# A change to a kernel

A Trainium2 kernel in raw Bass. Each change is traced through the code before it is run; then its result is given, and at the end why.

## The inputs

The reference program's inputs, by name, type and shape:

~~~text
x: float32 [8, 128, 256]
ctx_2048: float32 [8, 128, 256]
mask_Bx1x2048_fk1: float32 [8, 1, 256]
mask_BxS2_bk0: bool [8, 128]
L0_xattn_Wq: float32 [128, 128]
L0_xattn_bq: float32 [128]
L0_xattn_Wk: float32 [128, 128]
L0_xattn_bk: float32 [128]
L0_xattn_Wv: float32 [128, 128]
L0_xattn_bv: float32 [128]
L0_ffn_gate_w: float32 [256, 8]
L0_ffn_gate_b: float32 [8]
L0_ffn_w1: float32 [8, 256, 1024]
L0_ffn_b1: float32 [8, 1024]
L0_ffn_w2: float32 [8, 1024, 256]
L0_ffn_b2: float32 [8, 256]
L1_xattn_context_lens: int32 [1]
L1_xattn_Wq: float32 [256, 256]
L1_xattn_bq: float32 [256]
L1_xattn_gq: float32 [256]
L1_xattn_Wk: float32 [256, 256]
L1_xattn_bk: float32 [256]
L1_xattn_gk: float32 [256]
L1_xattn_Wv: float32 [256, 256]
L1_xattn_bv: float32 [256]
L1_xattn_Wk_img: float32 [256, 256]
L1_xattn_bk_img: float32 [256]
L1_xattn_gk_img: float32 [256]
L1_xattn_Wv_img: float32 [256, 256]
L1_xattn_bv_img: float32 [256]
L1_xattn_Wo: float32 [256, 256]
L1_xattn_bo: float32 [256]
L1_ffn_W1: float32 [1024, 256]
L1_ffn_b1: float32 [1024]
L1_ffn_W2: float32 [256, 1024]
L1_ffn_b2: float32 [256]
L1_ffn_s_act1: float32 [1]
L1_ffn_s_act2: float32 [1]
L2_xattn_Wq: float32 [256, 2048]
L2_xattn_Wk: float32 [256, 2048]
L2_xattn_Wv: float32 [256, 2048]
L2_xattn_Wo: float32 [2048, 256]
L2_ffn_W: float32 [256, 256]
L2_ffn_b: float32 [256]
L2_ffn_lora_A: float32 [8, 16, 256]
L2_ffn_lora_B: float32 [8, 256, 16]
L2_ffn_gate_w: float32 [8, 256]
L2_ffn_gate_b: float32 [8]
L3_ffn_attn_norm_w: float32 [256]
L3_ffn_q_w: float32 [2048, 256]
L3_ffn_k_w: float32 [512, 256]
L3_ffn_v_w: float32 [512, 256]
L3_ffn_o_w: float32 [256, 2048]
L3_ffn_q_norm_w: float32 [128]
L3_ffn_k_norm_w: float32 [128]
L3_ffn_ffn_norm_w: float32 [256]
L3_ffn_gate_w: float32 [8, 256]
L3_ffn_wg: float32 [8, 176, 256]
L3_ffn_wu: float32 [8, 176, 256]
L3_ffn_wd: float32 [8, 256, 176]
~~~

## The kernel

This version passes the check below. Parts that the changes do not touch are left out, as marked.

~~~python
from contextlib import ExitStack
import numpy as np
import concourse.bass as bass
from concourse import mybir
F32 = mybir.dt.float32
BF16 = mybir.dt.bfloat16
U8 = mybir.dt.uint8
U32 = mybir.dt.uint32
I32 = mybir.dt.int32
ALU = mybir.AluOpType
ACT = mybir.ActivationFunctionType
AX = mybir.AxisListType
B, T, D = 8, 128, 256
NT = B * T
KD = D // 128
# ... lines 16 to 19 left out
FC = F0 // 128
# ... lines 21 to 25 left out
LN_FIRST = B
class Arena:
    def __init__(self, base):
        self.base, self.at = base, 0
    def view(self, shape, dtype=F32):
        n = int(np.prod(shape[1:]))
        words = {F32: n, BF16: (n + 1) // 2, U8: (n + 3) // 4}[dtype]
        assert self.at + words <= self.base.shape[1], (self.at + words, self.base.shape)
        flat = self.base[0:shape[0], self.at:self.at + words]
        self.at += words
        if dtype != F32:
            flat = flat.bitcast(dtype)
        if len(shape) == 2:
            return flat
        names = "abcdef"[:len(shape) - 1]
        return flat.rearrange(f"p ({' '.join(names)}) -> p {' '.join(names)}",
                              **dict(zip(names, shape[1:])))
def rows(ap, n=128):
    return ap.broadcast_to([n, ap.shape[-1]])
def build(nc, x, ctx, ctxT, mask, maskT, kvmask, a_wqT, a_wkT, a_wvT, a_bq, a_bk, a_bv, a_sel,
# ... lines 46 to 50 left out
    with ex:
# ... lines 52 to 55 left out
        P = ex.enter_context(nc.psum_tensor("P", [128, 8, 512], F32))
        X = sb("X", [128, B, D])
        XN = sb("XN", [128, B, D])
        XNT = sb("XNT", [128, KD, NT + T])
        CX = sb("CX", [128, B, D])
        CT = sb("CT", [128, KD, NT + T])
        idf = sb("idf", [128, 128])
# ... lines 63 to 70 left out
        big2 = sb("big2", [128, 10240])
        big3 = sb("big3", [128, 10800])
# ... lines 73 to 76 left out
        ln_st, ln_mv, ln_ve, ln_rs, xn_ready = map(
            sem, ("ln_st", "ln_mv", "ln_ve", "ln_rs", "xn_ready"))
        tb_pe, tb_ev = sem("tb_pe"), sem("tb_ev")
# ... lines 80 to 93 left out
        def ln_apply(dve, call, u, b):
            dve.wait_ge(ln_rs, call + 1)
            dve.tensor_scalar(XN[:, b, :], X[:, b, :], lmv[:, u, 0:1], lrs[:, u, :],
                              ALU.subtract, ALU.mult).then_inc(xn_ready, 1)
        def ln_rsqrt(pool, call, u):
            pool.wait_ge(ln_ve, call + 1)
            pool.tensor_tensor(lrs[:, u, :], lve[:, u, :], mhalf[:, 0:1], ALU.pow).then_inc(ln_rs, 1)
        def transposes_pe(pe, s, src):
            for b in range(B):
                pe.wait_ge(xn_ready, B * s + b + 1)
                if B * (s - 1) + b >= 2:
                    pe.wait_ge(tb_ev, B * (s - 1) + b - 1)
                for k in range(KD):
                    t = pe.transpose(P[:, b % 2, k * 128:k * 128 + 128],
                                     src[:, b, k * 128:k * 128 + 128], idf[:, :])
                t.then_inc(tb_pe, 1)
        def transposes_act(act, s):
            for b in range(B):
                act.wait_ge(tb_pe, B * (s - 1) + b + 1)
                act.activation(XNT[:, :, b * T:b * T + T],
                               P[:, b % 2, 0:256].rearrange("p (k t) -> p k t", k=KD),
                               ACT.Copy).then_inc(tb_ev, 1)
        a2, a3 = Arena(big2), Arena(big3)
        third = Arena(big1)
        third.at = 8192
# ... lines 119 to 155 left out
        a_ldv, a_qb, a_ve, a_ab, a_free = map(sem, ("a_ldv", "a_qb", "a_ve", "a_ab", "a_free"))
        def s0_loads(sp):
# ... lines 158 to 165 left out
            sp.dma_start(idf[:, :], ident).then_inc(ld_id, 16)
# ... lines 167 to 217 left out
        def s0_pe(pe):
            def project(n):
                pe.wait_ge(xn_ready, n + 1)
# ... lines 221 to 402 left out
        def s0_act(act):
# ... lines 404 to 411 left out
            def values(n):
# ... lines 413 to 415 left out
                act.activation(Vt.rearrange("p c d -> p (c d)"), P[:, 6, 0:256], ACT.Copy).then_inc(a_ve, 1)
# ... lines 417 to 423 left out
            def take_sums(m):
# ... lines 425 to 427 left out
                act.activation(AB.rearrange("p s t -> p (s t)"), P[:, 4, :], ACT.Copy).then_inc(a_ab, 1)
# ... lines 429 to 546 left out
        (b_ld, b_lg, b_lgT, b_lt, b_LG, b_cT, b_cTs, b_up, b_h, b_dn, b_acc) = (
            sem("b_" + n) for n in "ld lg lgT lt LG cT cTs up h dn acc".split())
# ... lines 549 to 591 left out
        def logits_pe(pe, c, weights, loaded, pe_done, act_done, turned):
            pe.wait_ge(loaded[0], loaded[1])
            for t in range(2):
                pe.wait_ge(tb_ev, B * (c - 1) + 4 * t + 4)
# ... lines 596 to 603 left out
        def logits_act(act, pe_done, act_done):
            for t in range(2):
                act.wait_ge(pe_done, t + 1)
                act.activation(lgT[:, 512 * t:512 * t + 512], P[0:NE, 2 + t, :], ACT.Copy).then_inc(act_done, 1)
# ... lines 608 to 611 left out
        def s1_rows(sp):
            sp.wait_ge(b_ld, 80)
            for b in range(B):
                sp.wait_ge(xn_ready, B + b + 1)
                sp.dma_start(XD[128 * b:128 * b + 128, :], XN[:, b, :]).then_inc(b_xd, 16)
# ... lines 617 to 619 left out
        def s1_sp(sp):
            def weights1(j, e):
                sp.dma_start(w1x[j % 3], b_w1[bass.ds(e, 1)].rearrange("a p n -> p (a n)")).then_inc(b_w[j % 3], 16)
            def weights2(j, e):
                sp.dma_start(w2x[j % 3], b_w2[bass.ds(e, 1)].rearrange("a p (f d) -> p (a f) d", f=FC)).then_inc(
                    b_w[j % 3], 16)
            sp.wait_ge(b_pos, POS0 + 8)
            for j in range(NB):
                e = sp.value_load(eb[0:1, j:j + 1], min_val=0, max_val=NE - 1)
                if j >= 3:
                    sp.wait_ge(b_h, FC * (j - 2))
# ... lines 631 to 649 left out
        def s1_pe(pe):
# ... lines 651 to 684 left out
            def up(j):
                pe.wait_ge(b_w[j % 3], 32 * (j // 3) + 32)
                pe.wait_ge(b_xt, XT0 + j + 1)
                if j >= 2:
                    pe.wait_ge(b_h, FC * (j - 1))
# ... lines 690 to 695 left out
            def down(j):
                if j >= 2:
                    pe.wait_ge(b_y, Y0 + j - 1)
                for f in range(FC):
                    pe.wait_ge(b_h, FC * j + f + 1)
# ... lines 701 to 713 left out
        def s1_act(act):
# ... lines 715 to 721 left out
            for j in range(NB):
                for f in range(FC):
                    if f % 4 == 0:
                        act.wait_ge(b_up, FC * j + f + 4)
# ... lines 726 to 729 left out
        def s1_dve(dve):
# ... lines 731 to 795 left out
            def turned(j):
                dve.wait_ge(b_tr, TR0 + j + 1)
                if j >= 2:
                    dve.wait_ge(b_up, FC * (j - 1))
# ... lines 800 to 808 left out
        def first_half(dve, b):
            signal, at = b_ga[b // 2]
            dve.wait_ge(signal, at + 32)
# ... lines 812 to 855 left out
        def before(n, k=1, j=None):
# ... lines 857 to 862 left out
        ar3.at = 2304
# ... lines 864 to 871 left out
        d_hf = ar2.view([128, FC, T])
        d_hq = ar2.view([128, FC, T], BF16)
        d_tmp = ar2.view([128, D])
# ... lines 875 to 879 left out
        after = Arena(big3)
        after.at = ar3.at
# ... lines 882 to 884 left out
        d_w1q, d_w2q = low3.view([128, KD, F0], BF16), low3.view([128, FC, D], BF16)
        d_all = low3.view([128, 2 * 128])
        d_bt = [ar3.view([128, D]) for _ in range(3)] + [sm.view([128, D]) for _ in range(2)]
        d_b2b = d_bt[0]
        d_b1c = sm.view([128, FC])
        d_bs = [sm.view([128, FC]) for _ in range(4)]
        d_sc = sm.view([128, 16])
        d_am = sm.view([128, 2])
        SCRM = nc.dram_tensor("scr_m", (128, 2), F32, kind="Internal").ap()
        (d_ld, d_st, d_q, d_up, d_h, d_hs, d_hq_, d_dn, d_yb, d_acc) = (
            sem("d_" + n) for n in "ld st q up h hs hq dn yb acc".split())
        c_m = [sm.view([128, 8]) for _ in range(2)]
        c_sst, c_vet, c_rst = (sm.view([128, 2, 2]) for _ in range(3))
        (c_ld, c_pj, c_tr, c_s, c_t, c_pv, c_y, c_qkf, c_v, c_qkn, c_mx, c_PTv, c_rz, c_o, c_x, c_ss, c_qkT, c_exp,
# ... lines 899 to 909 stand in the diff
                             (cwo, c_wo.rearrange("(k p) n -> p k n", p=128)), (cbqk, rows(c_bqk)),
                             (cgqk, rows(c_gqk)), (cbv, rows(c_bv)), (cbo, rows(c_bo)), (hm, head16)):
                sp.dma_start(dst, src).then_inc(c_ld, 16)
            for dst, src in ((d_w1f, d_w1.rearrange("(k p) f -> p k f", p=128)),
                             (d_w2f, d_w2.rearrange("(f p) d -> p f d", p=128)), (d_b1c, d_b1), (d_b2b, rows(d_b2)),
                             (d_sc[:, 0:1], rows(d_s1)), (d_sc[:, 1:2], rows(d_s2))):
                sp.dma_start(dst, src).then_inc(d_ld, 16)
        D_READY = 43
        def prepare(dve, j):
            ts, tt = dve.tensor_scalar, dve.tensor_tensor
            w1, w2 = d_w1f.rearrange("p k f -> p (k f)"), d_w2f.rearrange("p f d -> p (f d)")
            q1, q2 = d_w1q.rearrange("p k f -> p (k f)"), d_w2q.rearrange("p f d -> p (f d)")
# ... lines 922 to 973 left out
            elif j == 18:
                signed(d_b1c, d_sc[:, 12:13], b1r, b1s, 25)
            elif j == 19:
                limit(d_b2b, d_sc[:, 11:12], b2a_, 30)
            elif j == 20:
                rounded(b2a_, b2r, b2m, 34)
            elif j == 21:
                signed(d_b2b, d_sc[:, 9:10], b2r, b2s, 39)
        QK_BANK, V_BANK = ([4 * (n == 1) + i for n in range(B)] for i in range(2))
        def s23_pe(pe):
            def project_context(n):
                if n >= 2:
# ... lines 986 to 992 stand in the diff
                                  stop=(k == KD - 1))
            def project_rows(n):
                pe.wait_ge(tb_ev, B + n + 1)
                for k in range(KD):
                    t = pe.matmul(P[:, QK_BANK[n], 0:D], XNT[:, k, n * T:n * T + T], cw[:, k, 0:D], start=(k == 0),
                                  stop=(k == KD - 1))
                t.then_inc(c_pj, 1)
            def turn_routed(b):
                pe.wait_ge(xn_ready, 2 * B + b + 1)
                if b > 0:
                    pe.wait_ge(tb_ev, B + b)
                for k in range(KD):
                    t = pe.transpose(P[:, 7, k * T:k * T + T], XN[:, b, k * 128:k * 128 + 128], idf[:, :])
                t.then_inc(tb_pe, 1)
# ... lines 1007 to 1011 left out
            def scores(h):
# ... lines 1013 to 1015 left out
                if h == 1:
                    pe.wait_ge(c_qkT, 2)
                    pe.wait_ge(c_v, 2)
# ... lines 1019 to 1032 left out
            def weigh(h):
# ... lines 1034 to 1036 left out
                pe.wait_ge(c_v, n + 1)
                if c == 0 and n > 0:
                    pe.wait_ge(c_x, n)
                for what in range(2):
                    for i in range(2):
                        for r in range(4):
                            j = 2 * r + i
                            t = pe.matmul(P[32 * r:32 * r + 32, 6, c * D + what * T:c * D + what * T + T],
                                          c_one[:, i, :] if what else c_vp[n % 3][:, 8 * c + j, :],
                                          c_pt[h % 2][:, j, :], start=(i == 0), stop=(i == 1))
                t.then_inc(c_pv, 1)
            def output(n):
                pe.wait_ge(c_o, 2 * n + 2)
# ... lines 1050 to 1079 stand in the diff
            project_context(1)
            turn_routed(0)
            for w in WINDOWS:
                k, odd = divmod(w, 2)
                if 0 <= w + 1 < HALVES:
                    scores(w + 1)
                if 0 <= w < HALVES:
                    turn_probs(w)
                if not odd:
                    if 0 <= k - 1 < B:
                        output(k - 1)
                    if 0 <= k - 3 < B:
                        down(k - 3)
                    if 2 <= k + 2 < B:
                        project_context(k + 2)
                        project_rows(k + 2)
                    elif k == -2:
# ... lines 1097 to 1103 stand in the diff
                        project_rows(1)
                if 0 <= k - 2 < B:
                    up(k - 2, odd)
                if 0 <= w < HALVES:
# ... lines 1108 to 1113 stand in the diff
                if h >= 2:
                    act.wait_ge(c_pv, h - 1)
                act.activation(c_pt[h % 2][:, 0:4, :].rearrange("p j t -> p (j t)"), P[:, 2 + 2 * (h % 2), :],
                               ACT.Copy).then_inc(c_PT, 1)
# ... lines 1118 to 1134 left out
            def copy_qk(n):
                act.wait_ge(c_tr, n + 1)
                if n >= 2:
# ... lines 1138 to 1153 stand in the diff
                act.wait_ge(tb_pe, B + b + 1)
                act.activation(XNT[:, :, b * T:b * T + T], P[:, 7, 0:D].rearrange("p (k t) -> p k t", k=KD),
                               ACT.Copy).then_inc(tb_ev, 1)
            act.wait_ge(d_st, D_READY)
            copy_routed(0)
            for w in WINDOWS:
                k, odd = divmod(w, 2)
                if 0 <= w < HALVES:
                    copy_probs(w)
                if 0 <= w + 1 < HALVES:
                    exps(w + 1)
                if not odd:
                    if 0 <= k + 2 < B:
# ... lines 1167 to 1179 stand in the diff
                if n > 0:
                    dve.wait_ge(c_ss, n)
                    dve.wait_ge(c_qkn, n)
                dve.tensor_tensor(c_qk.rearrange("p a d -> p (a d)"), P[:, QK_BANK[n], :], cbqk, ALU.add).then_inc(c_qkf, 1)
            def values(n):
# ... lines 1185 to 1190 left out
                t.then_inc(c_v, 1)
# ... lines 1192 to 1200 left out
            def maxima(h):
# ... lines 1202 to 1204 left out
                bank = 2 + 2 * (h % 2)
# ... lines 1206 to 1213 left out
            def divide(h):
# ... lines 1215 to 1224 left out
            def apply(what, n):
                i = LN23[what, n]
                ln_apply(dve, LN_FIRST + 2 * B + i, i % 2, n)
            def add(n):
                dve.wait_ge(c_y, n + 1)
                dve.wait_ge(c_cb, n + 2)
                dve.tensor_tensor(X[:, n, :], X[:, n, :], P[:, 6, 0:D], ALU.add).then_inc(c_x, 1)
                moments("attend", n, (c_x, n + 1))
            def quantise(n, i):
                h = d_hf[:, 4 * i:4 * i + 4, :].rearrange("p f t -> p (f t)")
                dve.wait_ge(d_h, 2 * n + i + 1)
                dve.tensor_scalar(h, h, 15.0, ROUND, ALU.min, ALU.add).then_inc(d_hs, 1)
                dve.wait_ge(d_hs, 2 * n + i + 1)
                if n > 0:
                    dve.wait_ge(d_dn, n)
                dve.tensor_scalar(d_hq[:, 4 * i:4 * i + 4, :].rearrange("p f t -> p (f t)"), h, ROUND, None,
                                  ALU.subtract).then_inc(d_hq_, 1)
            def feed(n):
# ... lines 1243 to 1249 stand in the diff
                moments("feed", n, (d_acc, n + 1))
            first_half(dve, 0)
# ... lines 1252 to 1255 left out
            for w in WINDOWS:
                k, odd = divmod(w, 2)
                if 0 <= w - 1 < HALVES:
                    divide(w - 1)
                if 0 <= w + 1 < HALVES:
# ... lines 1261 to 1263 left out
                if not odd:
# ... lines 1265 to 1268 left out
                    if 0 <= k - 1 < B:
                        apply("attend", k - 1)
                    if 0 <= k - 3 < B:
                        apply("feed", k - 3)
# ... lines 1273 to 1275 left out
                else:
                    if 0 <= k + 2 < B:
                        normalise(k + 2)
                    if 0 <= k - 2 < B:
                        quantise(k - 2, 0)
# ... lines 1281 to 1286 stand in the diff
                if n >= 2:
                    pool.wait_ge(c_qkn, n - 1)
# ... lines 1289 to 1300 left out
            def bias(n):
# ... lines 1302 to 1308 stand in the diff
                pool.wait_ge(d_q, 3 * n + 2)
                if n >= 2:
                    pool.wait_ge(d_up, 2 * n - 2)
                pool.tensor_scalar(d_xq[n % 2], d_xt, ROUND, None, ALU.subtract).then_inc(d_q, 1)
            def routed(b):
                ln_rsqrt(pool, LN_FIRST + B + b, b % 2)
# ... lines 1315 to 1326 left out
            for w in WINDOWS:
# ... lines 1328 to 1330 left out
                if not odd:
                    if 0 <= k - 1 < B:
                        ln_rsqrt(pool, LN_FIRST + 2 * B + LN23["attend", k - 1], LN23["attend", k - 1] % 2)
                    if 0 <= k - 3 < B:
                        ln_rsqrt(pool, LN_FIRST + 2 * B + LN23["feed", k - 3], LN23["feed", k - 3] % 2)
# ... lines 1336 to 1339 left out
                else:
                    if 0 <= k < B:
                        bias(k)
                    if 0 <= k + 2 < B:
# ... lines 1344 to 1356 stand in the diff
        SCALE = float(HD ** -0.5)
        NF = D + 128 + NE
        f_ws = fr2.view([128, KD, NF])
        f_lbs = fr2.view([128, D])
        f_bs = fr2.view([128, NF])
        f_XA, f_xc, f_xaT = (fr2.view([128, 128]) for _ in range(3))
        f_tmp = fr2.view([128, D])
        (f_ld, f_pj, f_one, f_x1, f_g, f_ex, f_c, f_t, f_T, f_y, f_x2) = (
            sem("f_" + n) for n in "ld pj one x1 g ex c t T y x2".split())
        m_u8 = fr2.view([128, NT], U8)
        m_mul = fr2.view([128, NT])
# ... lines 1368 to 1376 left out
        h_an, h_fn = fr2.view([128, D]), fr2.view([128, D])
        h_qw, h_kw, h_c, h_sn, h_ca = (fr2.view([128, 128]) for _ in range(5))
        h_Cq, h_Sq, h_Ck, h_Sk = (fr2.view([128, 128]) for _ in range(4))
        h_cm = fr2.view([128, 4, T], BF16)
        H2 = [fr2.view([128, D]) for _ in range(2)]
        h_hh = fr2.view([128, D])
# ... lines 1383 to 1390 stand in the diff
        h_mx, h_bi, h_z, h_r = ([sm.view([128, 4]) for _ in range(2)] for _ in range(4))
        h_ys, h_yv, h_yr = (sm.view([128, 1]) for _ in range(3))
        NM = 4 * B
# ... lines 1394 to 1396 left out
        (h_tab, h_h2, h_r1, h_qrd, h_k1, h_k2, h_krd, h_vs, h_max, h_bias, h_rz, h_pn, h_oT, h_hid, h_x,
         i_LG, i_a, i_acc) = dve_again = (
            a_zero, a_one, a_max, a_m, a_x, a_mp, a_mtc, a_exs, a_free, a_rz, a_o, a_tmq, c_qkf, c_v, c_qkn,
            c_rz, c_mx, c_PTv)
        h_qss, h_kss, h_qT, h_kT, h_exp, h_PT, h_yss, i_lgT, i_sl, h_s0 = act_again = (
            a_e, c_ss, c_qkT, c_exp, c_PT, d_h, b_lgT, b_cTs, b_h, a_ab)
# ... lines 1403 to 1409 stand in the diff
        def row_at(G, first):
# ... lines 1411 to 1413 left out
        for G in range(4, 2 * NM + 8):
            for what, first in (("full", 5), ("lora", 8), ("memory", 11), ("out", NM + 5)):
                if row_at(G, first) is not None:
                    ENDS.append((what, row_at(G, first)))
            for what, first in (("full", 4), ("lora", 7), ("memory", 10)):
                if row_at(G, first) is not None:
                    MEANS.append((what, row_at(G, first)))
# ... lines 1421 to 1423 left out
        XN_AT = {what: 5 * B + i + 1 for i, what in enumerate(ENDS)}
        LN_AT = {what: i for i, what in enumerate(MEANS)}
        TB_AT = {what: 4 * B + i + 1 for i, what in enumerate(TURNS)}
        def s4_sp(sp):
            sp.wait_ge(xn_ready, 3 * B)
            for w, src in enumerate((e_wq, e_wk)):
# ... lines 1430 to 1432 left out
            for g in range(4):
                sp.dma_start(e_wvs[:, g], e_wv.rearrange("(k p) n -> p k n", p=128)[:, :, 512 * g:512 * g + 512]
# ... lines 1435 to 1444 stand in the diff
            wq = h_wq.rearrange("(k p) n -> p k n", p=128)
# ... lines 1446 to 1455 left out
            sp.wait_ge(e_qk, NM)
# ... lines 1457 to 1463 stand in the diff
                    pe.wait_ge(e_qkT, m)
                for j in range(4):
                    for k in range(KD):
                        pe.matmul(P[:, 0, j * T:j * T + T], e_wqk[:, g, 0, k, j * 128:j * 128 + 128],
                                  XNT[:, k, b * T:b * T + T], start=(k == 0), stop=(k == KD - 1))
# ... lines 1469 to 1490 left out
            def turn_probs4(m):
# ... lines 1492 to 1494 left out
                for j in range(4):
                    t = pe.transpose(P[:, 5, j * T:j * T + T], e_p[m % 2][:, j, :], idf[:, :])
                t.then_inc(e_t, 1)
            def weigh4(m):
                pe.wait_ge(e_PT, m + 1)
                pe.wait_ge(e_vs, m + 1)
                for j in range(4):
                    t = pe.matmul(P[:, 5, j * T:j * T + T], e_V[m % 2][:, j * 128:j * 128 + 128], e_pt[:, j, :],
                                  start=True, stop=True)
                t.then_inc(e_pv, 1)
# ... lines 1505 to 1510 stand in the diff
                    t = pe.matmul(P[:, 7, 0:D], e_o[:, j, :], e_wos[:, 4 * g + j, :], start=(g == 0 and j == 0),
# ... lines 1512 to 1514 left out
            def turn_rows(what, b, src):
                for k in range(KD):
                    t = pe.transpose(P[:, 6, k * T:k * T + T], src[:, k * 128:k * 128 + 128], idf[:, :])
                t.then_inc(tb_pe, 1)
            def first(G):
                b = row_at(G, 12)
                if b is not None:
                    pe.wait_ge(h_h2, b + 1)
                    pe.wait_ge(f_x2, min(b + 2, B))
                    turn_rows("grouped", b, H2[b % 2])
            def second(G):
                if row_at(G, 5) is not None:
                    b = row_at(G, 5)
# ... lines 1528 to 1533 stand in the diff
                    pe.wait_ge(f_c, b + 1)
                    if b > 0:
                        pe.wait_ge(m_x, b)
                    pe.transpose(P[:, 6, 0:128], f_xc, idf[:, :]).then_inc(f_t, 1)
                elif row_at(G, 8) is not None:
                    b = row_at(G, 8)
                    pe.wait_ge(xn_ready, XN_AT["lora", b])
                    pe.wait_ge(tb_ev, TB_AT["memory", b] - 1)
                    turn_rows("memory", b, XN[:, b, :])
                elif row_at(G, 10) is not None:
# ... lines 1544 to 1546 left out
                    pe.transpose(P[:, 6, 0:T], m_t, idf[:, :]).then_inc(m_tr, 1)
            def third(G):
                if row_at(G, 5) is not None:
                    b = row_at(G, 5)
                    pe.wait_ge(tb_ev, TB_AT["lora", b])
# ... lines 1552 to 1561 left out
                elif row_at(G, 8) is not None:
                    b = row_at(G, 8)
                    pe.wait_ge(tb_ev, TB_AT["memory", b])
# ... lines 1565 to 1572 left out
            def keys(b):
                if b > 0:
                    pe.wait_ge(h_vs, b)
                pe.wait_ge(tb_ev, TB_AT["grouped", b])
# ... lines 1577 to 1586 left out
            def queries(m):
# ... lines 1588 to 1591 left out
                if g == 0:
                    pe.wait_ge(tb_ev, TB_AT["grouped", b])
# ... lines 1594 to 1609 left out
            def scores(m):
                bank = 4 - 2 * (m % 2)
# ... lines 1612 to 1626 left out
            def weigh(m):
# ... lines 1628 to 1630 left out
                pe.matmul(P[:, 5, :], h_V[m // 4 % 2][:, 128 * (m % 4):128 * (m % 4) + 128],
                          h_pts.rearrange("p j t -> p (j t)"), start=True, stop=True).then_inc(h_pv, 1)
            def output(m):
# ... lines 1634 to 1637 left out
                for j in range(4):
                    t = pe.matmul(P[:, 7, 0:D], h_o[:, j, :], h_wos[:, 4 * g + j, :], start=(g == 0 and j == 0),
# ... lines 1640 to 1652 stand in the diff
                if m == CLEAR:
                    again(pe, pe_again)
# ... lines 1655 to 1667 left out
                if m == LAST:
                    turn_keys(0)
                    pe.wait_ge(e_exp, NM - 1)
# ... lines 1671 to 1676 stand in the diff
                    values4(m + 1)
# ... lines 1678 to 1683 stand in the diff
            scores(0)
            turn_queries(1)
            pe.wait_ge(h_ld2, 64)
            queries(2)
            for m in range(NM):
# ... lines 1689 to 1704 left out
                if m > 0:
                    output(m - 1)
# ... lines 1707 to 1712 left out
                if b + 1 < B and g == 3:
                    values(b + 1)
# ... lines 1715 to 1721 stand in the diff
                    act.wait_ge(e_s, m)
                act.activation(e_q.rearrange("p j t -> p (j t)"), P[:, 0, :], ACT.Copy)
                act.activation(e_k.rearrange("p j t -> p (j t)"), P[:, 1, :], ACT.Copy).then_inc(e_qkT, 1)
            def exps4(m):
# ... lines 1726 to 1728 left out
                for j in range(4):
                    t = act.activation(e_p[m % 2][:, j, :], P[:, 3 + m % 2, j * T:j * T + T], ACT.Exp,
                                       bias=e_bi[m % 2][:, j:j + 1], scale=SCALE, accum_out=e_z[m % 2][:, j:j + 1])
                t.then_inc(e_exp, 1)
            def copy_probs4(m):
# ... lines 1734 to 1736 left out
                act.activation(e_pt.rearrange("p j t -> p (j t)"), P[:, 5, :], ACT.Copy).then_inc(e_PT, 1)
            def copy_rows(what, b):
                act.wait_ge(tb_pe, TB_AT[what, b])
                act.activation(XNT[:, :, b * T:b * T + T], P[:, 6, 0:D].rearrange("p (k t) -> p k t", k=KD),
                               ACT.Copy).then_inc(tb_ev, 1)
# ... lines 1742 to 1748 left out
            def first(G):
# ... lines 1750 to 1755 left out
                if row_at(G, 11) is not None:
                    b = row_at(G, 11)
                    act.wait_ge(xn_ready, XN_AT["memory", b])
                    if b >= 2:
                        act.wait_ge(tb_pe, TB_AT["grouped", b - 2])
                    act.activation(H2[b % 2], XN[:, b, :], ACT.Square, accum_out=h_ss[:, b:b + 1]).then_inc(h_s0, 1)
            def second(G):
                if row_at(G, 5) is not None:
                    copy_rows("lora", row_at(G, 5))
                elif row_at(G, 7) is not None:
# ... lines 1766 to 1769 left out
                    act.activation(f_xaT, P[:, 6, 0:128], ACT.Copy).then_inc(f_T, 1)
                elif row_at(G, 8) is not None:
                    copy_rows("memory", row_at(G, 8))
                elif row_at(G, 10) is not None:
# ... lines 1774 to 1777 left out
                    act.activation(m_pt, P[:, 6, 0:T], ACT.Copy).then_inc(m_T, 1)
# ... lines 1779 to 1796 left out
            def copy_keys(b):
                act.wait_ge(h_kt, b + 1)
                act.activation(h_kTs.rearrange("p j t -> p (j t)"), P[:, 1, :], ACT.Copy).then_inc(h_kT, 1)
            def copy_queries(m):
                act.wait_ge(h_qt, m + 1)
                act.activation(h_qTs.rearrange("p j t -> p (j t)"), P[:, 3, :], ACT.Copy).then_inc(h_qT, 1)
            def exps(m):
# ... lines 1804 to 1806 left out
                for j in range(4):
                    t = act.activation(h_pr[m % 2][:, j, :], P[:, 4 - 2 * (m % 2), j * T:j * T + T], ACT.Exp,
# ... lines 1809 to 1811 left out
            def copy_probs(m):
# ... lines 1813 to 1815 left out
                act.activation(h_pts.rearrange("p j t -> p (j t)"), P[:, 5, :], ACT.Copy).then_inc(h_PT, 1)
            def out_squares(b):
                act.wait_ge(h_hid, b + 1)
# ... lines 1819 to 1826 stand in the diff
                if m == CLEAR:
# ... lines 1828 to 1838 left out
                if m == LAST:
                    copy_keys(0)
# ... lines 1841 to 1846 stand in the diff
            for m in range(NM):
# ... lines 1848 to 1861 left out
                    key_squares(b + 1)
# ... lines 1863 to 1869 stand in the diff
                    dve.wait_ge(e_pv, m - 1)
                dve.tensor_copy(e_V[m % 2], P[:, 2, :]).then_inc(e_vs, 1)
# ... lines 1872 to 1885 left out
            def copy_out4(m):
                dve.wait_ge(e_pv, m + 1)
                dve.tensor_copy(e_o.rearrange("p j t -> p (j t)"), P[:, 5, :]).then_inc(e_oT, 1)
# ... lines 1889 to 2011 left out
            def rotate_queries(m):
# ... lines 2013 to 2020 left out
                dve.tensor_tensor(h_qr[m % 2], h_t1, h_t2, ALU.add).then_inc(h_qrd, 1)
            def rotate_keys(b):
# ... lines 2023 to 2027 left out
                dve.tensor_tensor(h_t1, h_t1, h_t2, ALU.add).then_inc(h_k2, 1)
# ... lines 2029 to 2046 left out
            def divide(m):
# ... lines 2048 to 2055 left out
            def hidden(b):
# ... lines 2057 to 2059 left out
                dve.tensor_tensor(h_hh, P[:, 7, 0:D], XN[:, b, :], ALU.add).then_inc(h_hid, 1)
                dve.wait_ge(h_hid, b + 1)
                dve.tensor_tensor(X[:, b, :], X[:, b, :], h_hh, ALU.add).then_inc(h_x, 1)
            def normalise(b):
# ... lines 2064 to 2070 stand in the diff
                if m == CLEAR:
                    again(dve, dve_again)
                if m > 0:
                    copy_out4(m - 1)
# ... lines 2075 to 2084 stand in the diff
                middle(m)
                if m == LAST - 1:
# ... lines 2087 to 2094 left out
            divide(0)
# ... lines 2096 to 2181 left out
        ir1.at = 10240
# ... lines 2183 to 2185 left out
        ir3.at = NT
# ... lines 2187 to 2203 left out
        def s8_pe(pe):
            transposes_pe(pe, 8, XN)
            logits_pe(pe, 8, i_gs, (i_ld, 16), i_lg, i_lgT, i_lt)
            def up(r, q, u):
# ... lines 2208 to 2216 left out
            def down(r, q):
# ... lines 2218 to 2315 left out
            s8_pool(pool)
        @block.scalar
# ... lines 2318 to 2325 stand in the diff
            dve.wait_ge(a_msk, 32)
            ln_stats(dve, 0, 0, 0)
# ... lines 2328 to 2337 left out
            dve.memset(XNT[:, :, NT:], 0.0)
            dve.memset(CT[:, :, NT:], 0.0)
            dve.wait_ge(ld_id, 16)
# ... lines 2341 to 2355 stand in the diff
    dh = np.arange(128).reshape(16, 8).T.reshape(-1)
# ... lines 2357 to 2421 left out
~~~

## The check

Each version is built for the chip and then run in the instruction-level simulator with its race detector on. The run must end, and the outputs must be finite and agree with the reference within bounds. A version can fail by a data race, a semaphore race, a deadlock, NaN or inf, wrong values, a read of memory that it has not written, or a refusal by the build. The simulator fills memory that was never written with NaN and refuses most reads of bytes that still belong to an earlier tile. The race detector takes semaphore waits and drains, with what follows from them, as order. Queue order serves between TensorE's matmuls and transposes, except in the row-tile case below; on another engine it does not order a compute instruction's write after an earlier compute instruction's read, whatever the distance. It also counts as data races, when nothing orders them, two engines on one PSUM bank and 32-partition quadrant, reads included; two matmuls from different row tiles of one tiling mode into one bank and quadrant; and two Pool instructions in which different Q7 cores both read or both write the same 16 partitions, the cores being counted from each operand's start partition. A wait on an engine's compute instruction covers its earlier compute instructions. Most reads of SBUF or PSUM bytes last written under another tensor's name are refused, padding included.

## Change 1, to the kernel above

~~~diff
--- before.py
+++ after.py
@@ -899,11 +899,19 @@
          c_PT, c_cb, c_ve, c_rs, c_kbd) = (
             sem("c_" + n) for n in ("ld pj tr s t pv y qkf v qkn mx PTv rz o x ss qkT exp PT cb ve rs kbd").split())
         HALVES = 2 * B
-        WINDOWS = range(-4, 2 * B + 5)
+        WINDOWS = range(-4, 2 * B)
         ORDER = [("attend", 0), ("attend", 1)]
         for m in range(B):
             ORDER += [("attend", m + 2)] * (m + 2 < B) + [("feed", m)]
         LN23 = {what: i for i, what in enumerate(ORDER)}
+        FED = 6
+        TURNS23 = []
+        TURNED = {}
+        for k in range(B + 1):
+            TURNS23 += [("attend", k - 1)] * (0 <= k - 1 < B) + [("feed", k - 3)] * (0 <= k - 3 < FED)
+            TURNED[k] = 2 * B + len(TURNS23)
+        TB23 = {what: 2 * B + i + 1 for i, what in enumerate(TURNS23)}
+        FEED_BANK = [7] * FED + [6] * (B - FED)
         def s2_sp(sp):
             sp.wait_ge(xn_ready, 2 * B)
             for dst, src in ((cw, c_w.rearrange("(k p) n -> p k n", p=128)),
@@ -986,7 +994,7 @@
                     pe.wait_ge(c_qkT, n)
                     pe.wait_ge(c_v, n)
                 if n >= 4:
-                    pe.wait_ge(tb_ev, 2 * B + n - 3)
+                    pe.wait_ge(tb_ev, TURNED[n - 3])
                 for w, dst in ((1, P[:, QK_BANK[n], D:2 * D]), (2, P[:, V_BANK[n], 0:D])):
                     for k in range(KD):
                         pe.matmul(dst, CT[:, k, n * T:n * T + T], cw[:, k, w * D:w * D + D], start=(k == 0),
@@ -1050,30 +1058,38 @@
                 for k in range(KD):
                     t = pe.matmul(P[:, 6, 0:D], c_OT[:, k, :], cwo[:, k, :], start=(k == 0), stop=(k == KD - 1))
                 t.then_inc(c_y, 1)
-            def turn_rows(n):
-                pe.wait_ge(xn_ready, 3 * B + LN23["attend", n] + 1)
-                pe.wait_ge(c_v, min(n + 4, B))
-                pe.wait_ge(tb_ev, 2 * B + n)
-                for k in range(KD):
-                    t = pe.transpose(P[:, 1, k * T:k * T + T], XN[:, n, k * 128:k * 128 + 128], idf[:, :])
-                t.then_inc(tb_pe, 1)
+            def turn_rows(k, bank):
+                turns = [what for what in (("attend", k - 1), ("feed", k - 3)) if what in TB23]
+                pe.wait_ge(tb_ev, TURNED[k - 1])
+                pe.wait_ge(xn_ready, 3 * B + max(LN23[what] for what in turns) + 1)
+                if bank == 1:
+                    pe.wait_ge(c_v, min(k + 3, B))
+                else:
+                    pe.wait_ge(d_yb, FED)
+                for i, (what, n) in enumerate(turns):
+                    for j in range(KD):
+                        t = pe.transpose(P[:, bank, i * D + j * T:i * D + j * T + T], XN[:, n, j * 128:j * 128 + 128],
+                                         idf[:, :])
+                    t.then_inc(tb_pe, 1)
             def up(n, i):
                 if i == 0:
                     pe.wait_ge(d_q, 3 * n + 3)
-                    if n > 0:
+                    if n == FED:
+                        pe.wait_ge(c_x, B)
+                    elif n > 0:
                         pe.wait_ge(d_yb, n)
                 else:
                     pe.wait_ge(d_h, 2 * n + 1)
                 for f in range(4):
                     for k in range(KD):
-                        t = pe.matmul(P[:, 7, f * T:f * T + T],
+                        t = pe.matmul(P[:, FEED_BANK[n], f * T:f * T + T],
                                       d_w1q[:, k, 512 * i + 128 * f:512 * i + 128 * f + 128], d_xq[n % 2][:, k, :],
                                       start=(k == 0), stop=(k == KD - 1))
                 t.then_inc(d_up, 1)
             def down(n):
                 pe.wait_ge(d_hq_, 2 * n + 2)
                 for f in range(FC):
-                    t = pe.matmul(P[:, 7, 0:D], d_hq[:, f, :], d_w2q[:, f, :], start=(f == 0), stop=(f == FC - 1))
+                    t = pe.matmul(P[:, FEED_BANK[n], 0:D], d_hq[:, f, :], d_w2q[:, f, :], start=(f == 0), stop=(f == FC - 1))
                 t.then_inc(d_dn, 1)
             pe.wait_ge(c_ld, 112)
             project_context(0)
@@ -1097,7 +1113,7 @@
                         project_rows(0)
                 else:
                     if 0 <= k - 1 < B:
-                        turn_rows(k - 1)
+                        turn_rows(k, 1)
                     if 0 <= k + 2 < B:
                         turn(k + 2)
                     if k == -2:
@@ -1108,6 +1124,7 @@
                     weigh(w)
                 if 1 <= w + 5 < B:
                     turn_routed(w + 5)
+            return output, turn_rows, up, down
         def s23_act(act):
             def copy_probs(h):
                 act.wait_ge(c_t, h + 1)
@@ -1138,16 +1155,19 @@
                     act.wait_ge(c_s, 2 * n - 2)
                     act.wait_ge(c_kbd, 2 * n - 2)
                 act.activation(c_qT[n % 2].rearrange("p j t -> p (j t)"), P[:, QK_BANK[n], :], ACT.Copy).then_inc(c_qkT, 1)
-            def copy_rows(n):
-                act.wait_ge(tb_pe, 2 * B + n + 1)
-                act.activation(XNT[:, :, n * T:n * T + T], P[:, 1, 0:D].rearrange("p (k t) -> p k t", k=KD),
-                               ACT.Copy).then_inc(tb_ev, 1)
+            def copy_rows(k, bank):
+                act.wait_ge(tb_pe, TURNED[k])
+                for i, (what, n) in enumerate((("attend", k - 1), ("feed", k - 3))):
+                    if (what, n) in TB23:
+                        act.activation(XNT[:, :, n * T:n * T + T],
+                                       P[:, bank, i * D:i * D + D].rearrange("p (k t) -> p k t", k=KD),
+                                       ACT.Copy).then_inc(tb_ev, 1)
             def relu(n, i):
                 act.wait_ge(d_up, 2 * n + i + 1)
                 if n > 0:
                     act.wait_ge(d_hq_, 2 * n - 1 + i)
                 for f in range(4):
-                    t = act.activation(d_hf[:, 4 * i + f, :], P[:, 7, f * T:f * T + T], ACT.Relu,
+                    t = act.activation(d_hf[:, 4 * i + f, :], P[:, FEED_BANK[n], f * T:f * T + T], ACT.Relu,
                                        bias=d_b1c[:, 4 * i + f:4 * i + f + 1], scale=d_sc[:, 12:13])
                 t.then_inc(d_h, 1)
             def copy_routed(b):
@@ -1167,13 +1187,14 @@
                         squares(k + 2)
                 else:
                     if 0 <= k - 1 < B:
-                        copy_rows(k - 1)
+                        copy_rows(k, 1)
                     if 0 <= k + 2 < B:
                         copy_qk(k + 2)
                 if 0 <= k - 2 < B:
                     relu(k - 2, odd)
                 if 1 <= w + 5 < B:
                     copy_routed(w + 5)
+            return copy_rows, relu
         def s23_dve(dve):
             def bias(n):
                 dve.wait_ge(c_pj, n + 1)
@@ -1243,7 +1264,7 @@
                 dve.wait_ge(d_dn, n + 1)
                 if n > 0:
                     dve.wait_ge(d_acc, n)
-                dve.scalar_tensor_tensor(out=d_tmp, in0=P[:, 7, 0:D], scalar=d_sc[:, 9:10], in1=d_b2b, op0=ALU.mult,
+                dve.scalar_tensor_tensor(out=d_tmp, in0=P[:, FEED_BANK[n], 0:D], scalar=d_sc[:, 9:10], in1=d_b2b, op0=ALU.mult,
                                          op1=ALU.add).then_inc(d_yb, 1)
                 dve.wait_ge(d_yb, n + 1)
                 dve.tensor_tensor(X[:, n, :], X[:, n, :], d_tmp, ALU.add).then_inc(d_acc, 1)
@@ -1281,6 +1302,7 @@
                         quantise(k - 2, 1)
                 if 2 <= w + 6 < B:
                     routed_row(dve, w + 6)
+            return divide, add, quantise, feed, apply
         def s23_pool(pool):
             def rms(n):
                 pool.wait_ge(c_ss, n + 1)
@@ -1302,7 +1324,7 @@
                 pool.wait_ge(xn_ready, 2 * B + n + 1)
                 pool.tensor_tensor(X[:, n, :], X[:, n, :], cbo, ALU.add).then_inc(c_cb, 1)
             def quantise(n):
-                pool.wait_ge(tb_ev, 2 * B + n + 1)
+                pool.wait_ge(tb_ev, TB23["attend", n])
                 pool.tensor_scalar(d_xt, XNT[:, :, n * T:n * T + T], d_sc[:, 6:7], 7.0, ALU.mult, ALU.min).then_inc(d_q, 1)
                 pool.wait_ge(d_q, 3 * n + 1)
                 pool.tensor_scalar(d_xt, d_xt, -8.0, ROUND, ALU.max, ALU.add).then_inc(d_q, 1)
@@ -1344,13 +1366,20 @@
                         diagonal(k + 2)
                     if 0 <= k - 1 < B:
                         quantise(k - 1)
+            for what in (("attend", B - 1), ("feed", B - 3)):
+                ln_rsqrt(pool, LN_FIRST + 2 * B + LN23[what], LN23[what] % 2)
+            quantise(B - 1)
+            for what in (("feed", B - 2), ("feed", B - 1)):
+                ln_rsqrt(pool, LN_FIRST + 2 * B + LN23[what], LN23[what] % 2)
         e_wqk = big1[:, 0:8192].rearrange("p (g w k n) -> p g w k n", g=4, w=2, k=KD)
         e_wvs = big1[:, 8192:12288].rearrange("p (g k n) -> p g k n", g=4, k=KD)
         e_wos = big1[:, 12288:16384].rearrange("p (h d) -> p h d", h=H)
-        er3, fr2 = Arena(big3), Arena(big2)
-        e_q, e_k, e_pt, e_o = (er3.view([128, 4, T]) for _ in range(4))
-        e_p = [er3.view([128, 4, T]) for _ in range(2)]
-        e_V = [er3.view([128, 512]) for _ in range(2)]
+        fr2 = Arena(big2)
+        def heads3(at):
+            return big3[:, at:at + 512].rearrange("p (j t) -> p j t", j=4)
+        e_q, e_k, e_pt, e_o = map(heads3, (2304, 2816, 5888, 6400))
+        e_p = [heads3(4352), heads3(4864)]
+        e_V = [big3[:, 3328:3840], big3[:, 6912:7424]]
         e_mx, e_bi, e_z, e_r = ([sm.view([128, 4]) for _ in range(2)] for _ in range(4))
         (e_ld, e_s, e_qk, e_v, e_t, e_pv, e_y, e_qkT, e_exp, e_PT, e_max, e_bias, e_rz, e_pn, e_vs, e_oT, e_x) = (
             sem("e_" + n) for n in "ld s qk v t pv y qkT exp PT max bias rz pn vs oT x".split())
@@ -1383,8 +1412,9 @@
         h_V = [fr2.view([128, 512]) for _ in range(2)]
         h_qr = [fr2.view([128, 4, T]) for _ in range(2)]
         h_o = fr2.view([128, 4, T])
-        h_qTs, h_kr, h_kTs, h_pts, h_t1, h_t2, h_jq, h_jk = (er3.view([128, 4, T]) for _ in range(8))
-        h_pr = [er3.view([128, 4, T]) for _ in range(2)]
+        h_qTs, h_kr, h_kTs, h_pts, h_t1, h_t2, h_jq, h_jk = map(
+            heads3, (0, 512, 1024, 1536, 7424, 7936, 8448, 8960))
+        h_pr = [heads3(9472), heads3(9984)]
         h_ss, h_sv, h_sr = (sm.view([128, B]) for _ in range(3))
         h_qs, h_qv, h_rq = (sm.view([128, 4, 4]) for _ in range(3))
         h_ks, h_kv, h_rk = (sm.view([128, 4]) for _ in range(3))
@@ -1403,7 +1433,7 @@
         h_v0, h_r0, h_qve, h_rqs, h_kve, h_rks, h_yve, h_yrs, i_cc = pool_again = (
             a_qkf, a_vp, a_p, a_parts, a_cc, c_cb, c_ve, c_rs, a_rt)
         h_ld, h_ld2, h_lt, i_ld, i_z = map(sem, ("h_ld", "h_ld2", "h_lt", "i_ld", "i_z"))
-        CLEAR = 3
+        CLEAR = 6
         def again(eng, sems):
             for s in sems:
                 eng.sem_clear(s)
@@ -1435,10 +1465,11 @@
                              ).then_inc(e_ld, 16)
             sp.dma_start(e_wos, e_wo.rearrange("(h p) d -> p h d", p=128)).then_inc(e_ld, 16)
         def s57_sp(sp):
-            sp.wait_ge(xn_ready, 5 * B)
+            sp.wait_ge(xn_ready, 3 * B + LN23["attend", B - 1] + 1)
             for dst, src in ((f_ws, f_w.rearrange("(k p) n -> p k n", p=128)), (f_lbs, f_lb), (f_bs, rows(f_bias))):
                 sp.dma_start(dst, src).then_inc(f_ld, 16)
             sp.dma_start(m_u8, rows(kvmask)).then_inc(m_ld, 16)
+            sp.wait_ge(xn_ready, 5 * B)
             for dst, src in ((h_an, rows(h_norm)), (h_fn, rows(i_norm)), (h_qw, rows(h_qn)), (h_kw, rows(h_kn)),
                              (h_c, h_cos), (h_sn, h_sin), (h_ca, causal)):
                 sp.dma_start(dst, src).then_inc(h_lt, 16)
@@ -1457,7 +1488,8 @@
             sp.dma_start(h_wos[:, 0:8], wo[:, 0:8]).then_inc(h_ld2, 16)
             sp.wait_ge(e_v, NM - 2)
             sp.dma_start(h_wos[:, 8:16], wo[:, 8:16]).then_inc(h_ld2, 16)
-        def s47_pe(pe):
+        def s47_pe(pe, last_rows):
+            output2, turn_rows23, up3, down3 = last_rows
             def queries4(m):
                 b, g = divmod(m, 4)
                 if m > 0:
@@ -1505,6 +1537,8 @@
             def output4(m):
                 b, g = divmod(m, 4)
                 pe.wait_ge(e_oT, m + 1)
+                if m == 0:
+                    pe.wait_ge(tb_ev, TURNED[B])
                 if g == 0 and b > 0:
                     pe.wait_ge(e_x, b)
                 for j in range(4):
@@ -1528,6 +1562,8 @@
                     pe.wait_ge(xn_ready, XN_AT["full", b])
                     if b > 0:
                         pe.wait_ge(m_a, b)
+                    else:
+                        pe.wait_ge(tb_ev, 4 * B)
                     turn_rows("lora", b, XN[:, b, :])
                 elif row_at(G, 7) is not None:
                     b = row_at(G, 7)
@@ -1640,13 +1676,23 @@
                                   stop=(g == 3 and j == 3))
                 if g == 3:
                     t.then_inc(h_y, 1)
-            transposes_pe(pe, 4, XN)
+            def turn_fed():
+                pe.wait_ge(d_yb, B)
+                pe.wait_ge(xn_ready, 5 * B)
+                for i in range(B - FED):
+                    for k in range(KD):
+                        t = pe.transpose(P[:, 6, i * D + k * T:i * D + k * T + T], XN[:, FED + i, k * 128:k * 128 + 128],
+                                         idf[:, :])
+                    t.then_inc(tb_pe, 1)
             pe.wait_ge(e_ld, 208)
-            pe.wait_ge(tb_ev, 4 * B)
+            pe.wait_ge(tb_ev, TURNED[B - 1])
             queries4(0)
             keys4(0)
+            output2(B - 1)
             values4(0)
+            down3(B - 3)
             scores4(0)
+            up3(B - 2, 0)
             queries4(1)
             keys4(1)
             for m in range(NM):
@@ -1671,6 +1717,14 @@
                     turn_queries(0)
                     queries(1)
                 second(m)
+                if m == 0:
+                    turn_rows23(B, 7)
+                if m == 1:
+                    down3(B - 2)
+                if m == 2:
+                    up3(B - 1, 1)
+                if m == 3:
+                    down3(B - 1)
                 if m > 0:
                     output4(m - 1)
                 if m + 1 < NM:
@@ -1678,6 +1732,10 @@
                 if m == LAST:
                     values(0)
                 third(m)
+                if m < 2:
+                    up3(B - 2 + m, 1 - m)
+                if m == 4:
+                    turn_fed()
                 weigh4(m)
             pe.wait_ge(e_exp, NM)
             pe.wait_ge(h_tab, 2)
@@ -1715,7 +1773,8 @@
                 third(NM + m)
                 weigh(m)
             output(NM - 1)
-        def s47_act(act):
+        def s47_act(act, last_rows):
+            copy_rows23, relu = last_rows
             def copy_qk4(m):
                 act.wait_ge(e_qk, m + 1)
                 if m > 0:
@@ -1819,8 +1878,8 @@
                 act.wait_ge(h_kss, min(b + 2, B))
                 act.activation(h_jk[:, 0:2, :].rearrange("p j t -> p (j t)"), h_hh, ACT.Square,
                                accum_out=h_ys).then_inc(h_yss, 1)
-            transposes_act(act, 4)
             copy_qk4(0)
+            relu(B - 2, 0)
             copy_qk4(1)
             exps4(0)
             for m in range(NM):
@@ -1841,6 +1900,17 @@
                     copy_queries(0)
                     query_squares(1)
                 second(m)
+                if m == 0:
+                    copy_rows23(B, 7)
+                    relu(B - 2, 1)
+                if m in (1, 2):
+                    relu(B - 1, m - 1)
+                if m == 4:
+                    act.wait_ge(tb_pe, 4 * B)
+                    for i in range(B - FED):
+                        act.activation(XNT[:, :, (FED + i) * T:(FED + i) * T + T],
+                                       P[:, 6, i * D:i * D + D].rearrange("p (k t) -> p k t", k=KD),
+                                       ACT.Copy).then_inc(tb_ev, 1)
             exps(0)
             copy_queries(1)
             query_squares(2)
@@ -1863,7 +1933,8 @@
                 if b + 1 < B and g == 2:
                     copy_keys(b + 1)
             out_squares(B - 1)
-        def s47_dve(dve):
+        def s47_dve(dve, last_rows):
+            divide2, add2, quantise, feed, apply = last_rows
             def copy_values4(m):
                 dve.wait_ge(e_v, m + 1)
                 if m >= 2:
@@ -2064,7 +2135,12 @@
                 dve.wait_ge(h_yrs, b + 1)
                 dve.scalar_tensor_tensor(out=XN[:, b, :], in0=h_hh, scalar=h_yr, in1=h_fn, op0=ALU.mult,
                                          op1=ALU.mult).then_inc(xn_ready, 1)
+            divide2(HALVES - 1)
+            add2(B - 1)
             copy_values4(0)
+            feed(B - 3)
+            apply("attend", B - 1)
+            apply("feed", B - 3)
             maxima4(0)
             divide4(0)
             for m in range(NM):
@@ -2075,10 +2151,18 @@
                 if m + 1 < NM:
                     maxima4(m + 1)
                 early(m)
+                if m in (2, 4):
+                    apply("feed", B - 3 + m // 2)
                 if m + 1 < NM:
                     divide4(m + 1)
+                if m in (1, 3):
+                    feed(B - 2 + m // 2)
+                if m + 1 < NM:
                     copy_values4(m + 1)
-                if m == 2:
+                if m in (0, 2):
+                    for i in range(2):
+                        quantise(B - 2 + m // 2, i)
+                if m == 5:
                     masks()
                 if m == CLEAR + 3:
                     tables()
@@ -2318,8 +2402,7 @@
         def _(act):
             s0_act(act)
             s1_act(act)
-            s23_act(act)
-            s47_act(act)
+            s47_act(act, s23_act(act))
             s8_act(act)
         @block.vector
         def _(dve):
@@ -2341,15 +2424,13 @@
             dve.tensor_copy(idb[:, :], idf[:, :]).then_inc(cst_v, 1)
             s0_dve(dve)
             s1_dve(dve)
-            s23_dve(dve)
-            s47_dve(dve)
+            s47_dve(dve, s23_dve(dve))
             s8_dve(dve)
         @block.tensor
         def _(pe):
             s0_pe(pe)
             s1_pe(pe)
-            s23_pe(pe)
-            s47_pe(pe)
+            s47_pe(pe, s23_pe(pe))
             s8_pe(pe)
 def _layout(i):
     c = np.ascontiguousarray
~~~

### Trace

1. The hunks, in order.
- `WINDOWS` ends at 15, not 20; new `FED = 6`, `TURNS23`, `TURNED`, `TB23`, `FEED_BANK`.
- `project_context`: `tb_ev` wait becomes `TURNED[n - 3]`.
- `turn_rows(k, bank)` turns attend and feed rows into one bank; `up`, `down` use `FEED_BANK`; `up(6, 0)` waits `c_x >= 8`.
- ACT `copy_rows(k, bank)`, `relu`, DVE `feed`: the same banks. Pool `quantise` waits `TB23`; Pool gains a tail.
- `e_*` and `h_*` tiles move to fixed offsets in `big3`.
- `CLEAR` 3 to 6; `s57_sp` starts its first loads earlier.
- `s47_pe`, `s47_act`, `s47_dve`: `transposes_pe/act(4)` go; the last rows of stages 2 and 3 are interleaved; `turn_fed` uses bank 6; `masks()` moves to m = 5.

2. Counts. `TURNS23` by k: k=1 a0; k=2 a1; k=3 a2, f0; k=4 a3, f1; up to k=8 a7, f5. That is 14 turns: `TURNED` = 16, 17, 18, 20, 22, 24, 26, 28, 30 for k = 0..8. `turn_fed` adds 2, giving 32 = 4B, which matches `TB_AT` starting at 33. `ORDER` gives `LN23` a7 = 12, f5 = 13, f6 = 14, f7 = 15. DVE applies a7, f5, f6 (m=2), f7 (m=4), and the Pool tail runs in that order. The counts agree.

3. Loop turns in bank 1. At k=3, PE waits `tb_ev >= 18`, `xn_ready >= 24+3+1 = 28` (f0 has index 3), `c_v >= 6`, the old `min(n + 4, B)` with n = 2. DVE applies f0 at w=6, PE turns at w=7. ACT waits `TURNED[3] = 20` before either copy, so it never reads bank 1 during the second pair of transposes. `project_context(5)` writes bank 1 after `tb_ev >= TURNED[2] = 18`, and `project_context(6)` at w=8 waits 20. Bank 1 is ordered.

4. Does `copy_rows` overwrite `XNT` block k-3 while Pool's `quantise(k-3)` still reads it? `up(n, 0)` waits `d_q >= 3n+3` at w = 2n+4; the feed turn of row n is at w = 2n+7, and ACT waits on `tb_pe`. The chain covers it. For row 7, `up3(7, 0)` at m=1 precedes `turn_fed` at m=4.

5. Bank 6 in the tail. PE: `output2(7)`, `down3(5)` (bank 7), `up3(6,0)` after `c_x >= 8`, which is `add2(7)`, the DVE reader of bank 6. `up3(6,1)` waits `d_h >= 13`; `down3(6)` waits `d_hq_ >= 14`, behind `d_h >= 14`; `up3(7,0)` waits `d_yb >= 7`; `up3(7,1)` waits `d_h >= 15`; `down3(7)` waits `d_hq_ >= 16`; `turn_fed` waits `d_yb >= 8`. `second(5)` with b = 0 waits `tb_ev >= 32`. Each hand-over of bank 6 has its wait.

6. Bank 7. `turn_rows23(8, 7)` waits `d_yb >= 6`, the read of `feed(5)`, and `xn_ready >= 38`. `output4(0)` waits `tb_ev >= 30`, after ACT's copies. Closed.

7. Deadlock? PE m=0 needs `apply("feed", 5)`, which DVE issues before `maxima4(0)`; it needs `down3(5)`, already issued. `quantise(6, 1)` on DVE at m=0 needs `relu(6,1)`, which needs `up3(6,1)`, ahead of `weigh4(0)` on PE. `up3(7,0)` at PE m=1 needs `feed(6)` at DVE m=1, behind `copy_out4(0)` and `maxima4(2)`, and ahead of `copy_values4(2)`; `down3(6)` precedes it on PE. Pool's `quantise(7)` needs `tb_ev >= 29` from ACT m=0. `turn_fed` at m=4 needs `xn_ready >= 40` from DVE m=4, behind `copy_out4(3)` only. No cycle appears in the printed lines.

8. The removed block: `transposes_pe(pe, 4, XN)` and `pe.wait_ge(tb_ev, 4 * B)`. It waited `xn_ready` up to 40, so everything DVE and ACT did in stages 2 and 3 preceded `queries4(0)`. The replacement is `pe.wait_ge(tb_ev, TURNED[B - 1])`, value 28. What does 28 cover? It is ACT's `copy_rows(7, 1)` at w=15, after `copy_probs(15)` on ACT. The Trainium skill, PSUM page, gives ScalarE a strict FIFO queue, so ACT's own earlier reads are covered. Through `tb_pe >= 28` it covers PE's `turn_rows(7, 1)`, which waited `xn_ready >= 24+11+1 = 36`: DVE up to `apply("feed", 4)` at w=14. DVE's later work, at w=15, is not reached by this wait.

9. Banks 0, 1: last stage-2 readers are `copy_qk(7)`, `values(7)` (`c_v >= 8` waited at k=5) and `copy_rows(7, 1)`; all fall inside 28. `keys4(0)` into bank 1 is ordered.

10. Banks 2 to 5. The signal `c_PTv` sits in `dve_again`, so DVE copies a second half of the turned probabilities; ACT copies `c_pt[..][:, 0:4]` from bank `2 + 2*(h % 2)`, which points to banks 3 and 5 for DVE. `weigh(15)` reads all eight slices; its first waits (lines 1034 to 1036) are left out. It precedes `queries4(0)` on PE. `output2(7)` waits `c_o >= 16`, from `divide2(15)`, which DVE issues after its whole loop; `values4(0)` (bank 2), `scores4(0)` (bank 3) and later writes follow it. These banks close on `pe.wait_ge(c_o, 2 * n + 2)`.

11. New `big3` offsets. `low3` holds `d_w1q` (2×1024 bf16 = 1024 words), `d_w2q` (1024 words) and `d_all` (256): 2304 words, equal to `ar3.at = 2304`. The weights stay live until `down3(7)`, and the `e_*` tiles now start at 2304, above them; `h_qTs` to `h_pts` take 0 to 2048 and are first used at `LAST - 1`. The top is 9984+512 = 10496 ≤ 10800. `d_b2b = d_bt[0]` lies in `ar3`; its offset, and those of `c_pt`, `c_OT`, `cwo`, are in left-out lines. `copy_qk4(0)` writes words 2304 to 3327 before `output2(7)` is known complete; whether a live tile lies there cannot be read. The gaps 3840–4351, 5376–5887 are skipped.

12. `s57_sp` loads `f_ws`, `f_lbs`, `f_bs`, `m_u8` into low `big2` after `xn_ready >= 37`, i.e. `apply("attend", 7)`, behind `add2(7)` and so `output2(7)`. `d_hf`, `d_hq`, `d_tmp` in `big2` are still live then; their offsets follow views at lines 864 to 871, left out. The later loads wait for 40, as does `masks()` by position after `apply("feed", 7)`; the final reads of `d_hq` by PE are covered through `d_dn >= 8` in `feed(7)`.

13. Clears. `d_h`, `c_cb`, `c_PT` are among the cleared signals. Last `d_h` waits: PE `up3(7,1)` at m=2, DVE `quantise(7,1)` at m=2; ACT clears at m=6, after `tb_pe >= 32` at m=4, which follows `d_yb >= 8`. Both waits precede the clear. `c_cb` is last waited in `add2(7)`; Pool's clear line is left out. `d_tmp` rewrite waits `d_acc >= n`; `d_xq[1]` rewrite waits `d_up >= 12`.

14. Weighing. No printed line shows a fault: counts, banks 0 to 7 and queue orders close. The riskiest new PSUM access is `up3(B - 2, 0)` into bank 6, closed by `pe.wait_ge(c_x, B)`. What stays open are the overlaps in `big3` and `big2` from steps 11 and 12, whose offsets are unprinted; a fault there would show as a data race or as wrong values. The forecast is a pass.

Verdict before the run: it passes the check (chance of passing: 62 in 100).

### Result

The version passed the check.

## Why change 1 passed

A near version failed with a data race:

~~~text
PsumBankConflict: PSUM bank conflict (core 0): Activation READ(P) and the earlier PE WRITE(P) both use PSUM bank 1, partitions 0-31, and nothing orders them: the earlier instruction is PE instruction #1826 and engine Activation is only synchronized with PE instructions through #1824.
Prior Instruction I-10660 :  PE Matmult out=[dt.float32@P_set+896:[[4096, 128], [1, 128]]] in=[dt.float32@idf_set:[[128, 128], [1, 128]], dt.float32@XN_set+128:[[2048, 128], [1, 128]]] start_tensor_calc=True stop_tensor_calc=True is_transpose=True tile_size=(128, 128) tile_position=(0, 0)  update:S[tb_pe]++1
[cut]
~~~

From that version to this one:

~~~diff
--- before.py
+++ after.py
@@ -1157,7 +1157,7 @@
                 act.activation(c_qT[n % 2].rearrange("p j t -> p (j t)"), P[:, QK_BANK[n], :], ACT.Copy).then_inc(c_qkT, 1)
             def copy_rows(k, bank):
+                act.wait_ge(tb_pe, TURNED[k])
                 for i, (what, n) in enumerate((("attend", k - 1), ("feed", k - 3))):
                     if (what, n) in TB23:
-                        act.wait_ge(tb_pe, TB23[what, n])
                         act.activation(XNT[:, :, n * T:n * T + T],
                                        P[:, bank, i * D:i * D + D].rearrange("p (k t) -> p k t", k=KD),
@@ -1907,6 +1907,6 @@
                     relu(B - 1, m - 1)
                 if m == 4:
+                    act.wait_ge(tb_pe, 4 * B)
                     for i in range(B - FED):
-                        act.wait_ge(tb_pe, 4 * B - 1 + i)
                         act.activation(XNT[:, :, (FED + i) * T:(FED + i) * T + T],
                                        P[:, 6, i * D:i * D + D].rearrange("p (k t) -> p k t", k=KD),
~~~

The change packs two turned rows into one PSUM bank: `P[:, bank, i * D + j * T:...]`, columns 0 to 255 for i = 0 and 256 to 511 for i = 1, each with its own `tb_pe` increment. The deciding rule is in the check and in the Trainium skill, "PSUM — Partial Sum Buffer": two engines must be kept apart per bank and quadrant, even on disjoint columns; the chip raises an error and readers get wrong data.

The near version waited `act.wait_ge(tb_pe, TB23[what, n])` per copy. At k = 3 the first copy needed only 19, while the transposes that raise `tb_pe` to 20 could still write bank 1. The message fits: ACT is synchronized through PE #1824, and #1826 (I-10660) writes `P_set+896` = 512 + 256 + 128, bank 1, i = 1, j = 1, from `XN_set+128`, row 0: the turn ("feed", 0). The reader's own line is cut from the message; the ("feed", 0) copy waited 20, which covers #1826, so that leaves the ("attend", 2) copy.

`act.wait_ge(tb_pe, TURNED[k])` ahead of the loop waits 20, so both pairs have completed. Before the change, bank 1 held one row per turn, so one wait covered it. The second hunk does the same for bank 6: `4 * B` = 32 replaces 31 for i = 0; that conflict is not run. The pass is the simulator's only.

The trace in hindsight. The forecast was right. Step 3 decided it: "ACT waits `TURNED[3] = 20` before either copy" is the line whose absence the near run exposed. One clause of step 7 is false: `apply("feed", 7)` at DVE m=4 is not "behind `copy_out4(3)` only"; the printed loop also puts `maxima4(5)` ahead of it, and the trace did not follow its waits. No other printed line contradicts a step. The matching wait for bank 6, `act.wait_ge(tb_pe, 4 * B)`, was cited only in step 13 for the clears; step 5 never tested it against the second pair of `turn_fed` transposes. Step 10 guessed DVE's banks 3 and 5 from left-out lines; steps 11, 12 and the `c_cb` clear in step 13 rested on left-out offsets and lines. The pass settles, for the simulator, the open overlaps in `big3` and `big2` and the deadlock question of step 7.

To carry over. When a change packs a second TensorE output into free columns of a PSUM bank and quadrant that another engine reads, check that the reader's first wait counts the increment of the last write into that bank and quadrant, not only the write of its own columns, unless the later write itself waits for the reader.
